# A change to a kernel

A Trainium2 kernel in raw Bass. Each change is traced through the code before it is run; then its result is given, and at the end why.

## The inputs

The reference program's inputs, by name, type and shape:

~~~text
x: float32 [8, 128, 128]
ctx_768: float32 [8, 128, 96]
L0_attn_W_in: float32 [128, 684]
L0_attn_W_out: float32 [256, 128]
L0_attn_dt_bias: float32 [4]
L0_attn_D_param: float32 [4]
L0_attn_Bn_g: float32 [64]
L0_attn_Bn_b: float32 [64]
L0_attn_Cn_g: float32 [64]
L0_attn_Cn_b: float32 [64]
L0_xattn_w_q: float32 [128, 1024]
L0_xattn_w_kv: float32 [96, 2048]
L0_xattn_w_out: float32 [1024, 128]
L0_xattn_b_out: float32 [128]
L0_ffn_w1: float32 [8, 512, 128]
L0_ffn_w2: float32 [8, 128, 256]
L0_ffn_router_w: float32 [8, 128]
L1_attn_W_qkv: float32 [384, 128]
L1_attn_b_qkv: float32 [384]
L1_attn_W_out: float32 [128, 128]
L1_attn_b_out: float32 [128]
L1_xattn_Wq: float32 [128, 1024]
L1_xattn_Wk: float32 [96, 1024]
L1_xattn_Wv: float32 [96, 1024]
L1_xattn_Wo: float32 [1024, 128]
L1_xattn_bo: float32 [128]
L1_xattn_q_down: float32 [128, 32]
L1_xattn_q_up: float32 [32, 1024]
L1_xattn_q_alpha: float32 [1]
L1_xattn_k_down: float32 [96, 32]
L1_xattn_k_up: float32 [32, 1024]
L1_xattn_k_alpha: float32 [1]
L1_xattn_v_down: float32 [96, 32]
L1_xattn_v_up: float32 [32, 1024]
L1_xattn_v_alpha: float32 [1]
L1_xattn_o_down: float32 [1024, 32]
L1_xattn_o_up: float32 [32, 128]
L1_xattn_o_alpha: float32 [1]
L1_xattn_Wk_ipa: float32 [96, 1024]
L1_xattn_Wv_ipa: float32 [96, 1024]
L1_ffn_w_router: float32 [128, 8]
L1_ffn_w_gating: float32 [128, 8]
L1_ffn_w_gate: float32 [8, 128, 512]
L1_ffn_w_up: float32 [8, 128, 512]
L1_ffn_w_down: float32 [8, 512, 128]
~~~

## The kernel

This version passes the check below. Parts that the changes do not touch are left out, as marked.

~~~python
from contextlib import ExitStack
import numpy as np
import concourse.bass as bass
from concourse import mybir
F32 = mybir.dt.float32
BF16 = mybir.dt.bfloat16
F32R = mybir.dt.float32r
ALU = mybir.AluOpType
ACT = mybir.ActivationFunctionType
AX = mybir.AxisListType.X
P = 128
NB = 8
D = 128
# ... lines 14 to 22 left out
NE = 8
# ... lines 24 to 50 left out
        self.bank = [ctx.enter_context(nc.psum_tensor(f"bank{n}", [P, 512], F32)) for n in range(8)]
        self.x = sb("x", [P, NB + 1, D])
        self.ctx_t = sb("ctx_t", [DC, NB + 1, P])
        self.ident = sb("ident", [P, P])
# ... lines 55 to 182 left out
    upper, strict, after = (sb(n, [P, P]) for n in ("upper", "strict", "after"))
# ... lines 184 to 189 left out
        self.pg = pg
# ... lines 191 to 272 left out
        self.pg, self.KS = pg, P - IPA if layer else P
# ... lines 274 to 302 left out
class MixSteps:
    NI = NB * IPA
    def __init__(self, pg, ctx, start, last_banks):
        self.pg, self.w, self.start = pg, pg.cross_w[1], start
# ... lines 307 to 319 left out
        self.before = {u: uses[i - 2] for i, u in enumerate(uses) if i >= 2 and u not in self.own_bank}
# ... lines 321 to 336 left out
    def tensor_product(self, pe, c, h):
# ... lines 338 to 340 left out
        ps = self.bank(u)
# ... lines 342 to 358 left out
    def tensor_wq_t(self, pe, h):
# ... lines 360 to 362 left out
        for t in range(4):
            mm = self.pg.nc.tensor.transpose(self.bank(u)[:, t * P:(t + 1) * P], self.w["q"][:, (4 * h + t) * P:(4 * h + t + 1) * P],
                                             self.pg.ident[:, :])
        mm.then_inc(self.ready, 1)
    def tensor_keys(self, pe, n, h):
        pg, u = self.pg, f"K{n}{h}"
# ... lines 369 to 374 left out
    def tensor_x(self, pe):
        self.free_bank(pe, "x")
        pe.wait_ge(self.xn_ready, 2)
        for n in range(2):
            mm = self.pg.nc.tensor.transpose(self.bank("x")[:, n * P:(n + 1) * P], self.start.xn[n][:, :], self.pg.ident[:, :])
# ... lines 380 to 506 left out
        V, (st, mv, ve, _) = self.pg.nc.vector, self.start.norm
# ... lines 508 to 561 left out
def state_space_project(pg, fold0, zx, br, logd, past, now, upper, strict, after):
# ... lines 563 to 565 left out
    with ExitStack() as ctx:
        (var_ready, rstd_ready, xn_ready, xt_ready, xt_copied, zx_ready, small_ready, zx_copied,
         small_copied, bc_var_ready, bc_rstd_ready, masks0, masks_done, order_sem, sp_in, sp_exp, sp_one, sp_ln, sg_done,
         phase_in, phase_ready, trig_in, trig_done, adt_ready, dec_done, shift_in, shifted, silu_done, sel_done) = pg.sems("sp", (
            "var_ready rstd_ready xn_ready xt_ready xt_copied zx_ready small_ready zx_copied "
            "small_copied bc_var_ready bc_rstd_ready masks_zeroed masks_done order softplus_in softplus_exp softplus_one "
            "softplus_ln sigmoid_done phase_in phase_ready trig_in trig_done adt_ready decay_done shift_in shifted silu_done sel_done"))
        sb = lambda n, s: pg.sbuf("sp_" + n, s, ctx=ctx)
        w_in, gb, dtb, dpar = (pg.ssm[n] for n in ("w_in", "gb", "dtb", "dpar"))
# ... lines 575 to 606 left out
        def _(sp):
            pg.wait_loads(sp, "w_in")
# ... lines 609 to 636 left out
        def _(pe):
            for b in range(NB):
                pe.wait_ge(xn_ready, b + 1)
                nc.tensor.transpose(pg.bank[b // 4][:, (b % 4) * P:(b % 4 + 1) * P], xn[:, b, :],
                                    pg.ident[:, :]).then_inc(xt_ready, 1)
            fold0.tensor_transposes(pe)
            pg.wait_loads(pe, "w_in")
            for b in range(NB):
                pe.wait_ge(xt_copied, b // 4 + 1)
                if b >= 2:
                    pe.wait_ge(zx_copied, b - 1)
                nc.tensor.matmul(pg.bank[2 + b % 2][:, :], xt[:, b, :], w_in[:, 0:2 * DI],
# ... lines 649 to 654 left out
                nc.tensor.matmul(pg.bank[4 + b % 2][:, 0:NBC], xt[:, b, :], w_in[:, 2 * DI:],
# ... lines 656 to 676 left out
        def _(act):
            for h in range(2):
                fold0.scalar_context(act, h)
            for h in range(2):
                act.wait_ge(xt_ready, 4 * h + 4)
                nc.scalar.copy(xt[:, 4 * h:4 * h + 4, :].rearrange("p b l -> p (b l)"),
                               pg.bank[h][:, :]).then_inc(xt_copied, 1)
# ... lines 684 to 705 left out
            nc.scalar.activation(zx[:, :, 0:DI], zx[:, :, 0:DI], ACT.Silu).then_inc(silu_done, 1)
# ... lines 707 to 798 left out
def state_space_mix(pg, start, zx, br, logd, past, now, upper, strict, after):
    nc = pg.nc
    w_out = pg.ssm["w_out"]
    with ExitStack() as ctx:
        steps = MixSteps(pg, ctx, start, (pg.bank[2], pg.bank[3], pg.bank[0]))
        (rl_first, rl_in, bct_ready, bct_copied, cb_ready, lg_ready, cbm_done, e_done, g_done, xs_done, own_done, y_ready,
         summed, y_done, yt_ready, yt_copied, o_ready, x_done) = pg.sems("sm", (
            "first_triangles rl_in bct_ready bct_copied cb_ready decay_sum_ready cb_masked decay_done mix_ready xs_done own_done y_ready "
# ... lines 807 to 812 left out
        bc_ps, lg_ps, y_ps = pg.bank[0:2], pg.bank[2:4], pg.bank[4:6]
        out_ps = y_ps
# ... lines 815 to 832 left out
        def _(pe):
            def transpose_bc(n, p):
                for k in range(2):
                    nc.tensor.transpose(bc_ps[p][0:NS, k * P:(k + 1) * P], br[:, n, k, :], pg.ident[:, :]).then_inc(bct_ready, 1)
# ... lines 837 to 852 left out
            def turn(j, p, ahead, nxt):
# ... lines 854 to 857 left out
                for h in range(SH):
                    mm = nc.tensor.matmul(y_ps[p][:, h * NS:(h + 1) * NS], g[p][:, h, :], xs[p][:, h, :],
                                          start=True, stop=True)
                mm.then_inc(y_ready, 1)
# ... lines 862 to 866 left out
                for t in range(2):
                    mm = nc.tensor.transpose(y_ps[p][:, DI + t * P:DI + (t + 1) * P], y[p][:, t * P:(t + 1) * P],
                                             pg.ident[:, :])
# ... lines 870 to 882 left out
        def _(act):
# ... lines 884 to 894 left out
            def turn(j, p, ahead, nxt):
# ... lines 896 to 899 left out
                nc.scalar.copy(yt[p][:, :, :].rearrange("p t l -> p (t l)"), y_ps[p][:, DI:2 * DI]).then_inc(yt_copied, 1)
# ... lines 901 to 907 left out
        def _(dve):
# ... lines 909 to 925 left out
            def turn(j, p, ahead, nxt):
                t = t1[p][:, :, :].rearrange("p h n -> p (h n)")
                dve.wait_ge(y_ready, j + 1)
                dve.wait_ge(own_done, j + 1)
                V.tensor_tensor(t, y_ps[p][:, 0:DI], t, ALU.add).then_inc(summed, 1)
# ... lines 931 to 987 left out
def cross_attention(pg, layer, side, ffn, start):
# ... lines 989 to 992 left out
    with ExitStack() as ctx:
# ... lines 994 to 1058 left out
        before = {u: max([count[v] for v in uses[:i] if bank_of(v) == bank_of(u)], default=0) for i, u in enumerate(uses)}
# ... lines 1060 to 1138 left out
        def _(pe):
# ... lines 1140 to 1142 left out
            def x_transpose(n):
                if n < NB:
                    free_bank(("x", n, 0))
                    pe.wait_ge(xn_ready, n + 1 - DONE)
                    mm = nc.tensor.transpose(proj[0][:, 0:P], xn[n % 2][:, :], pg.ident[:, :])
# ... lines 1148 to 1260 left out
            def image_transpose(n):
                free_bank(("p", n, 0))
                pe.wait_ge(p2_ready, n + 1)
                nc.tensor.transpose(proj[0][0:NH * IPA, 0:P], s2[n % 2][:, :, :].rearrange("p h k -> p (h k)"),
                                    pg.ident[:, :]).then_inc(proj_ready, 1)
# ... lines 1266 to 1558 left out
class ImageProducts:
    def __init__(self, pg, ctx):
        self.pg, self.w = pg, pg.cross_w[1]
# ... lines 1562 to 1564 left out
        self.ps = self.vt_ps = pg.bank[6]
    def tensor_keys(self, pe):
        for t in range(NT):
            mm = self.pg.nc.tensor.matmul(self.ps[:, t * 64:(t + 1) * 64], self.w["wq_t"][:, t, :],
                                          self.w["img2"][1][:, t, :, :].rearrange("p g n -> p (g n)"), start=True, stop=True)
        mm.then_inc(self.qk_ready, 1)
    def tensor_values(self, pe):
        pe.wait_ge(self.qk_copied, 1)
        for t in range(NT):
            mm = self.pg.nc.tensor.matmul(self.ps[:, t * 64:(t + 1) * 64], self.w["o"][:, t, :],
                                          self.w["img2"][0][:, t, :, :].rearrange("p g n -> p (g n)"), start=True, stop=True)
        mm.then_inc(self.vw_ready, 1)
    def tensor_transposes(self, pe, half):
# ... lines 1578 to 1580 left out
        for b in range(4 * half, 4 * half + 4):
            mm = self.pg.nc.tensor.transpose(self.vt_ps[0:NH * IPA, (b % 4) * P:(b % 4 + 1) * P],
                                             self.vwb[:, b, :, :].rearrange("p h k -> p (h k)"), self.pg.ident[:, :])
        mm.then_inc(self.vt_ready, 1)
    def scalar_keys(self, act):
        act.wait_ge(self.qk_ready, 1)
        self.pg.nc.scalar.mul(self.w["qk_image"][:, :, :].rearrange("p b (h k) -> p b h k", k=IPA),
                              self.ps[:, :].rearrange("p (h b k) -> p b h k", h=NH, b=NB), HD ** -0.5).then_inc(self.qk_copied, 1)
    def scalar_values(self, act):
        act.wait_ge(self.vw_ready, 1)
        self.pg.nc.scalar.copy(self.vwb[:, :, :, :], self.ps[:, :].rearrange("p (h b k) -> p b h k", h=NH, b=NB)).then_inc(self.vw_copied, 1)
# ... lines 1592 to 1595 left out
class FoldSteps:
    KS = P - IPA
    def __init__(self, pg, start, first_banks, last_banks):
        self.pg, self.start, self.banks, self.last_banks, self.w = pg, start, first_banks, last_banks, pg.cross_w[1]
# ... lines 1600 to 1613 left out
        self.before = {(u, b): ([v for v, c in last[:i] if c == b] or [None])[-1] for i, (u, b) in enumerate(last)}
# ... lines 1615 to 1642 left out
    def tensor_values_t(self, pe, k, weights_copied):
# ... lines 1644 to 1647 left out
        for t in range(4 * k, 4 * k + 4):
            mm = self.pg.nc.tensor.transpose(self.bank(f"wv_t{k}")[:, (t % 4) * P:(t % 4) * P + DC], self.w["v"][:, t * P:(t + 1) * P],
                                             self.pg.ident[0:DC, 0:DC])
# ... lines 1651 to 1670 left out
    def tensor_x(self, pe, maxima_read, count):
        pe.wait_ge(maxima_read, count)
        pe.wait_ge(self.xn_ready, 2)
        for n in range(2):
            mm = self.pg.nc.tensor.transpose(self.bank("x")[:, n * P:(n + 1) * P], self.start.xn[n][:, :], self.pg.ident[:, :])
# ... lines 1676 to 1737 left out
        V, (st, mv, ve, _) = self.pg.nc.vector, self.start.norm
# ... lines 1739 to 1762 left out
def self_attention(pg, start):
# ... lines 1764 to 1769 left out
    with ExitStack() as ctx:
        (wt_ready, zeroed, wt_copied, bias_scaled, var_ready, rstd_ready, norm_order, xn_ready, xt_ready, xt_copied,
         q_ready, k_ready, v_ready, q_copied, k_copied, v_added, s_ready, s_read, nm_ready, nmt_ready, nmt_copied,
         st_ready, bias_added, exp_done, av_ready, av_copied, avt_ready, rinv_done, o_done, ot_ready, ot_copied,
         out_ready, bo_added, x_done) = pg.sems("sa", (
            "wt_ready zeroed wt_copied bias_scaled var_ready rstd_ready norm_order xn_ready xt_ready xt_copied "
# ... lines 1776 to 1791 left out
        xt_ps, nmt_ps = q_ps[:, 0:P], q_ps[:, P:P + P // 2].bitcast(BF16)[:, 0:P]
# ... lines 1793 to 1803 left out
        def _(pool):
# ... lines 1805 to 1811 left out
            def gather(n):
                for k in range(2):
                    nc.gpsimd.indirect_dma_start(gathered[:, n, k, :], None, pg.moe_y,
                                                 bass.IndirectOffsetOnAxis(ap=pg.moe_index[:, n, k:k + 1], axis=0)).then_inc(pg.moe_gathered[n], 16)
            for k in range(SparseFeedForward.OUT):
                pool.wait_ge(pg.moe_y_out[k], 16 * len(range(k, SparseFeedForward.TILES, SparseFeedForward.OUT)))
# ... lines 1818 to 1835 left out
        def _(pe):
            def x_transpose(n):
# ... lines 1838 to 1842 left out
                nc.tensor.transpose(xt_ps, xn[n % 2][:, :], pg.ident[:, :]).then_inc(xt_ready, 1)
            def project_q(n):
                pe.wait_ge(xt_copied, n + 1)
# ... lines 1846 to 1880 left out
            def max_transpose(n):
                pe.wait_ge(nm_ready, 2 * n + 2)
                pe.wait_ge(xt_copied, min(n + 3, NB))
# ... lines 1884 to 1921 left out
            def values_transpose(j):
                pe.wait_ge(av_copied, j + 1)
                pe.wait_ge(k_copied, min(j + 3, NB))
                for c in range(NCH):
                    mm = nc.tensor.transpose(avt[:, c * P:(c + 1) * P], av_sb[:, c * P:(c + 1) * P], pg.ident[:, :])
                mm.then_inc(avt_ready, 1)
            def out_transpose(j):
                pe.wait_ge(o_done, j + 1)
                pe.wait_ge(v_added, min(j + 4, NB))
                nc.tensor.transpose(ot_ps, on[:, :], pg.ident[:, :]).then_inc(ot_ready, 1)
# ... lines 1932 to 1937 left out
            for k in range(4):
                nc.tensor.transpose(score_t[0][:, k * P:(k + 1) * P], w_nat[:, k, :], pg.ident[:, :]).then_inc(wt_ready, 1)
            steps.tensor_values_t(pe, 0, wt_copied)
            image.tensor_keys(pe)
            steps.tensor_values_t(pe, 1, wt_copied)
# ... lines 1943 to 1947 left out
            pe.wait_ge(wt_copied, 3)
# ... lines 1949 to 2012 left out
        def _(act):
            def copy_xt(n):
                act.wait_ge(xt_ready, n + 1)
                if n >= 2:
                    act.wait_ge(v_ready, n - 1)
                nc.scalar.copy(xt[n % 2][:, :], xt_ps).then_inc(xt_copied, 1)
# ... lines 2019 to 2037 left out
            nc.scalar.mul(wqk[:, 0, :, 0:W], heads(0), SCALE).then_inc(wt_copied, 1)
            nc.scalar.copy(wqk[:, 1, :, 0:W], heads(1)).then_inc(wt_copied, 1)
            nc.scalar.copy(wvo[:, :, :].rearrange("p t d -> p (t d)"), score_t[0][:, 2 * P:4 * P]).then_inc(wt_copied, 1)
# ... lines 2041 to 2089 left out
        def _(dve):
# ... lines 2091 to 2105 left out
            def norm_apply(n):
                dve.wait_ge(rstd_ready, n + 1)
                if n >= 2:
                    dve.wait_ge(xt_ready, n - 1)
# ... lines 2110 to 2211 left out
class FeedForward:
    EARLY = NB - 2
    def __init__(self, pg, layer, ctx, side):
        self.pg, self.layer = pg, layer
# ... lines 2216 to 2219 left out
        (self.router_in, self.norm_order, self.var_ready, self.rstd_ready, self.xn_ready, self.xt_ready, self.xt_copied,
         self.low_ready, self.router_t_ready, self.router_t_copied, self.lg_ready, self.lg_read, self.sub_done, self.e_done,
         self.ones_done, self.lower_done, self.order_sem) = pg.sems(f"rt{layer}", (
            "weights_in norm_order var_ready rstd_ready xn_ready xt_ready xt_copied low_ready weights_transposed weights_copied "
            "logits_ready logits_read shifted exp_done ones_done lower_done order"))
        (self.w_in_even, self.w_in_odd, self.wt_ready, self.down_copied, self.w_high, self.w_low, self.gu_ready, self.act_done,
         self.h_done, self.y_ready, self.x_done) = pg.sems(f"ex{layer}", (
            "even_weights_in odd_weights_in weights_transposed down_copied weights_high weights_low gate_up_ready "
            "act_done h_done y_ready x_done"))
# ... lines 2229 to 2240 left out
    def sync_load(self, sp, e):
        a, p = self.pg.a, e % 2
        w_in = (self.w_in_even, self.w_in_odd)[p]
        if self.layer:
            sp.dma_start(self.gate_up[p][:, 0, :], a["L1_ffn_w_gate"][e]).then_inc(w_in, 16)
            sp.dma_start(self.gate_up[p][:, 1, :], a["L1_ffn_w_up"][e]).then_inc(w_in, 16)
            sp.dma_start(self.down[p][:, :, :], a["L1_ffn_w_down"][e].rearrange("(t p) d -> p t d", p=P)).then_inc(w_in, 16)
        else:
            sp.dma_start(self.w1[p][:, :, :], a["L0_ffn_w1"][e].rearrange("(t p) d -> p t d", p=P)).then_inc(w_in, 16)
            sp.dma_start(self.w2[p][:, :], a["L0_ffn_w2"][e]).then_inc(w_in, 16)
# ... lines 2251 to 2263 left out
        V = self.pg.nc.vector
# ... lines 2265 to 2272 left out
    def vector_apply(self, dve, b):
        dve.wait_ge(self.rstd_ready, b + 1)
        if b >= 2:
            dve.wait_ge(self.xt_copied, b - 1)
        self.pg.nc.vector.tensor_scalar(self.xn[b % 2][:, :], self.pg.x[:, b, :], self.mv[:, b, 0:1], self.rs[:, b:b + 1],
                                        ALU.subtract, ALU.mult).then_inc(self.xn_ready, 1)
    def tensor_transpose(self, pe, b, dst, ready):
        pe.wait_ge(self.xn_ready, b + 1)
        self.pg.nc.tensor.transpose(dst, self.xn[b % 2][:, :], self.pg.ident[:, :]).then_inc(ready, 1)
    def scalar_copy(self, act, b, src, ready, count, read):
        act.wait_ge(ready, count)
        self.pg.nc.scalar.copy(self.xt[:, b, :], src).then_inc(self.xt_copied, 1)
        self.pg.nc.scalar.copy(self.xs[0][:, b * P:(b + 1) * P], src).then_inc(read, 1)
    def gpsimd_low(self, pool, b, read, count):
        pool.wait_ge(self.xt_copied, b + 1)
# ... lines 2288 to 2290 left out
    def tensor_early_weights(self, pe, k, bank, ready):
        if k == 0:
            self.wait_weights(pe, 0)
            for t in range(2 * self.FT):
                mm = self.pg.nc.tensor.transpose(bank[:, t * P:(t + 1) * P], self.w1[0][:, t, :], self.pg.ident[:, :])
        else:
            for t in range(self.FT):
                mm = self.pg.nc.tensor.transpose(bank[:, t * P:(t + 1) * P], self.w2[0][:, t * P:(t + 1) * P], self.pg.ident[:, :])
# ... lines 2299 to 2318 left out
    def late_buffers(self, ctx, side, o, qk, vo):
# ... lines 2320 to 2331 left out
        bank = self.pg.bank
        self.y_ps, self.gate_ps, self.up_ps, self.wt_ps = bank[0:2], bank[2:2 + BK], bank[2 + BK:2 + 2 * BK], bank[6:8]
        self.lg_ps, self.router_ps = self.y_ps[1][:, 128:128 + NB * K * NE], self.y_ps[0][:, 128:128 + NE]
        self.xt_ps = [self.y_ps[b - self.EARLY][:, 0:P] for b in range(self.EARLY, NB)]
# ... lines 2336 to 2345 left out
    def sync(self, sp, early_ready, early_count):
        for e in range(2, NE):
            if self.layer:
                sp.wait_ge(self.y_ready, 2 * e - 2)
# ... lines 2350 to 2354 left out
    def gpsimd(self, pool):
# ... lines 2356 to 2363 left out
        if self.layer:
            for e in range(1, NE):
                if e >= 2:
                    pool.wait_ge(self.y_ready, 2 * e - 2)
# ... lines 2368 to 2371 left out
    def tensor(self, pe, last_sum):
        pg, layer, nc, K, FT, EARLY, BK = self.pg, self.layer, self.pg.nc, self.K, self.FT, self.EARLY, self.BK
        PER, TB, F = 2 * FT, HALF // P, FT * P
        xt, xs, w_router, down, high, low, h = self.xt, self.xs, self.w_router, self.down, self.high, self.low, self.h
        y_ps, gate_ps, up_ps, wt_ps, lg_ps, xt_ps = self.y_ps, self.gate_ps, self.up_ps, self.wt_ps, self.lg_ps, self.xt_ps
        wt_ready, w_low, gu_ready, h_done, y_ready, x_done = (self.wt_ready, self.w_low, self.gu_ready, self.h_done, self.y_ready,
                                                              self.x_done)
        down_copied, lg_read, lg_ready, late_copied, xt_copied, low_ready = (
            self.down_copied, self.lg_read, self.lg_ready, self.late_copied, self.xt_copied, self.low_ready)
        def transpose_weights(e):
# ... lines 2382 to 2386 left out
            for t in range(2 * FT):
                mm = nc.tensor.transpose(wt_ps[0][:, t * P:(t + 1) * P], self.w1[p][:, t, :], pg.ident[:, :])
            mm.then_inc(wt_ready, 1)
            for t in range(FT):
                mm = nc.tensor.transpose(wt_ps[1][:, t * P:(t + 1) * P], self.w2[p][:, t * P:(t + 1) * P], pg.ident[:, :])
            mm.then_inc(wt_ready, 1)
        def hidden(e, n, t):
            p, k = e % 2, PER * e + n * FT + t
            if k >= BK:
                pe.wait_ge(h_done, k - BK + 1)
            cols = slice(n * HALF, (n + 1) * HALF)
            for g, ps in enumerate((gate_ps, up_ps)):
                for q, (wp, xp) in enumerate(((low, 0), (high, 1), (high, 0))):
                    mm = nc.tensor.matmul(ps[k % BK][:, :], wp[p][:, g, t * P:(t + 1) * P], xs[xp][:, cols],
                                          start=(q == 0), stop=(q == 2))
            mm.then_inc(gu_ready, 1)
        def output(e, n):
            p = e % 2
            pe.wait_ge(h_done, PER * e + (n + 1) * FT)
            if e:
                pe.wait_ge(x_done, 2 * e - 1 + n)
            elif n:
                pe.wait_ge(lg_read, K)
            for b in range(TB):
                for t in range(FT):
                    mm = nc.tensor.matmul(y_ps[n][:, b * D:(b + 1) * D], h[n][:, t, b * P:(b + 1) * P],
                                          down[p][:, t, :], start=(t == 0), stop=(t == FT - 1))
            mm.then_inc(y_ready, 1)
# ... lines 2415 to 2419 left out
        for t in range(FT):
# ... lines 2421 to 2423 left out
            if t == 0:
                pe.wait_ge(last_sum, 7)
                self.tensor_transpose(pe, NB - 2, xt_ps[0], self.xt_ready)
        if not layer:
            transpose_weights(1)
        self.tensor_transpose(pe, NB - 1, xt_ps[1], self.xt_ready)
        if not layer:
            pe.wait_ge(late_copied, 1)
            nc.tensor.transpose(self.router_ps, self.w_nat[:, :], pg.ident[0:NE, 0:NE]).then_inc(self.router_t_ready, 1)
# ... lines 2433 to 2440 left out
        for n in range(2):
            output(0, n)
        for e in range(1, NE):
# ... lines 2444 to 2454 left out
            for n in range(2):
                output(e, n)
    def scalar(self, act):
        pg, layer, nc, K, FT, EARLY, BK = self.pg, self.layer, self.pg.nc, self.K, self.FT, self.EARLY, self.BK
        PER, TB, F = 2 * FT, HALF // P, FT * P
        s, high, down, lg = self.s, self.high, self.down, self.lg
        gate_ps, wt_ps, xt_ps = self.gate_ps, self.wt_ps, self.xt_ps
        wt_ready, down_copied, w_high, gu_ready, act_done, h_done, y_ready = (
            self.wt_ready, self.down_copied, self.w_high, self.gu_ready, self.act_done, self.h_done, self.y_ready)
        late_copied, sub_done, e_done = self.late_copied, self.sub_done, self.e_done
        def weights_high(e):
            p = e % 2
            if layer:
                self.wait_weights(act, e)
                if e >= 2:
                    act.wait_ge(y_ready, 2 * e - 2)
                nc.scalar.copy(high[p][:, :, :], self.gate_up[p][:, :, :]).then_inc(w_high, 1)
            else:
                act.wait_ge(wt_ready, 2 * e - 1)
                if e >= 2:
                    act.wait_ge(y_ready, 2 * e - 2)
# ... lines 2476 to 2478 left out
        def silu(e, k):
            i = PER * e + k
            act.wait_ge(gu_ready, i + 1)
            if i >= BK:
                act.wait_ge(h_done, i - BK + 1)
            nc.scalar.activation(s[i % BK][:, :], gate_ps[i % BK][:, :], ACT.Silu).then_inc(act_done, 1)
        def copy_late(b):
            self.scalar_copy(act, b, xt_ps[b - EARLY], self.xt_ready, b - EARLY + 1, late_copied)
# ... lines 2487 to 2507 left out
    def vector(self, dve):
        pg, layer, nc, K, FT, EARLY, BK = self.pg, self.layer, self.pg.nc, self.K, self.FT, self.EARLY, self.BK
# ... lines 2510 to 2512 left out
        y_ps, up_ps, lg_ps = self.y_ps, self.up_ps, self.lg_ps
        lg_ready, lg_read, sub_done, e_done, act_done, h_done, y_ready, x_done = (
            self.lg_ready, self.lg_read, self.sub_done, self.e_done, self.act_done, self.h_done, self.y_ready, self.x_done)
        order_sem = self.order_sem
        o, V = Order(dve, order_sem), nc.vector
# ... lines 2518 to 2550 left out
        def product(e, k):
            i = PER * e + k
            dve.wait_ge(act_done, i + 1)
            if e and k % FT == 0:
                dve.wait_ge(y_ready, 2 * e - 1 + k // FT)
            V.tensor_tensor(h[k // FT][:, k % FT, :], s[i % BK][:, :], up_ps[i % BK][:, :], ALU.mult).then_inc(h_done, 1)
        def add(e, n):
            dve.wait_ge(y_ready, 2 * e + n + 1)
            if e:
                dve.wait_ge(x_done, 2 * e + n - 1)
            for b in range(TB):
                ins = V.scalar_tensor_tensor(pg.x[:, n * TB + b, :], y_ps[n][:, b * D:(b + 1) * D],
# ... lines 2563 to 2566 left out
        for e in range(NE):
            for k in range(PER):
                if e == 0 and not layer and k == FT:
                    self.weights_low(dve, V, 1)
                product(e, k)
# ... lines 2572 to 2574 left out
                router_shift()
                router_weights()
                if not layer:
                    keep_two_largest()
            for n in range(2):
                add(e, n)
# ... lines 2581 to 2587 stand in the diff
        (self.router_in, self.weights_in, self.norm_order, self.var_ready, self.rstd_ready, self.xn_ready, self.consts, self.consts_done,
         self.zeroed, self.zero_in, self.order_sem, self.mask_ready, self.before_done, self.index_ready) = pg.sems("rt0", (
            "weights_in expert_weights_in norm_order var_ready rstd_ready xn_ready constants constants_done zeroed zeros_in order "
            "mask_ready before_done index_ready"))
        (self.wt_ready, self.wt_copied, self.late_xt, self.late_copied, self.late_lg, self.late_lg_copied, self.counts_ready,
# ... lines 2593 to 2601 stand in the diff
        some = lambda k, n, s, dt=F32: [sb(f"{n}{p}", s, dt) for p in range(k)]
        self.st, self.mv, self.ve, self.rs = sb("st", [P, NB, 6]), sb("mv", [P, NB, 2]), sb("ve", [P, NB]), sb("rs", [P, NB])
        self.xn, self.xt = some(4, "xn", [P, D]), some(2, "xt", [P, P])
        self.w_router = sb("w_router", [P, NE])
        self.wt = sb("wt", [P, NE * self.WEIGHT])
        self.lg, self.spare = sb("lg", [P, NB, NE]), sb("spare", [P, 1])
        self.chosen, self.mask, self.before = sb("chosen", [P, NB, 2, NE]), sb("mask", [P, NB, NE], BF16), sb("before", [P, NB, NE], BF16)
# ... lines 2609 to 2613 left out
        self.upto = sb("upto", [1, NE, NE])
        self.tile_no = sb("tile_no", [1, self.TILES])
        self.filled, self.tiles, self.ends = sb("filled", [1, NE, NE]), sb("tiles", [1, NE]), sb("ends", [1, NE])
        self.past, self.past_tiles = sb("past", [1, self.TILES, NE]), sb("past_tiles", [1, self.TILES, NE])
        self.expert, self.skipped = sb("expert", [1, self.TILES]), sb("skipped", [1, self.TILES])
# ... lines 2619 to 2625 stand in the diff
        natural = self.pg.vo0[:, 0:3, :, :].rearrange("p b h e -> p (b h e)")
        self.w1 = natural[:, 0:NE * 4 * D].rearrange("p (e t d) -> p e t d", e=NE, t=4)
        self.w2 = natural[:, NE * 4 * D:NE * 6 * D].rearrange("p (e i) -> p e i", e=NE)
        self.exps, self.sums = qk[0][:, 0, 0:NB * NE].rearrange("p (b e) -> p b e", b=NB), qk[0][:, 1, 0:NB]
# ... lines 2630 to 2636 stand in the diff
            sp.dma_start(self.w_router[:, :], a["L0_ffn_router_w"].rearrange("e d -> d e")).then_inc(self.router_in, 16)
        sp.wait_ge(self.zeroed, 1)
        for table in (pg.moe_x, pg.moe_y):
            rows = table.rearrange("(p k r) d -> p k (r d)", p=P, k=8)
            for k in range(8):
                sp.dma_start(rows[:, k, :], self.wt[:, 0:self.BLOCKS * D // 8]).then_inc(self.zero_in, 16)
    def sync(self, sp, av_ready, count):
        a, pg = self.pg.a, self.pg
# ... lines 2645 to 2649 left out
        row = self.table_values(self.row_table, mybir.EngineType.SP, (self.BLOCKS - 1) * P)
        for k in range(4):
            sp.wait_ge(self.scattered[k], 64)
        for i in range(self.IN):
            self.load_tile(sp, i, row[i])
        for i in range(self.TILES):
            if i + self.IN < self.TILES:
                sp.wait_ge(self.xt_ready, i + 1)
                self.load_tile(sp, i + self.IN, row[i + self.IN])
            sp.wait_ge(self.y_copied, i + 1)
            sp.dma_start(pg.moe_y[bass.ds(row[i], P), :], self.y[i % self.OUT]).then_inc(pg.moe_y_out[i % self.OUT], 16)
    def table_values(self, table, engine, top):
        _, values = self.pg.nc.values_load_multi_w_load_instructions(
            table[0:1, 0:self.TILES], engines=[engine], min_val=0, max_val=top,
            skip_runtime_bounds_check_because="VectorE clamps every entry of the table")
        return values
    def load_tile(self, sp, i, row):
        sp.dma_start(self.x_in[i % self.IN], self.pg.moe_x[bass.ds(row, P), :]).then_inc(self.tile_in[i % self.IN], 16)
    def vector_stats(self, dve, b):
        V = self.pg.nc.vector
# ... lines 2670 to 2683 left out
    def tensor_transpose(self, pe, b, dst, ready):
        pe.wait_ge(self.xn_ready, b + 1)
        self.pg.nc.tensor.transpose(dst, self.xn[b % 4][:, :], self.pg.ident[:, :]).then_inc(ready, 1)
# ... lines 2687 to 2695 left out
        V = self.pg.nc.vector
# ... lines 2697 to 2701 left out
        V = self.pg.nc.vector
# ... lines 2703 to 2710 left out
        V = self.pg.nc.vector
# ... lines 2712 to 2715 left out
        with self.pg.nc.allow_low_precision(reason="whole numbers below 2 ** 24, one of eight is not zero"):
# ... lines 2717 to 2723 left out
    def gpsimd_constants(self, pool):
        g = self.pg.nc.gpsimd
        g.memset(self.wt[:, 0:self.BLOCKS * D // 8], 0.0).then_inc(self.zeroed, 1)
# ... lines 2727 to 2735 left out
        g.iota(self.tile_no[:, :], pattern=[[1, self.TILES]], base=0, channel_multiplier=0, **iota).then_inc(self.consts_done, 1)
# ... lines 2737 to 2751 left out
    def gpsimd_scatter(self, pool, b, places=(0, 1)):
        g, pg = self.pg.nc.gpsimd, self.pg
# ... lines 2754 to 2757 left out
        for k in places:
            g.indirect_dma_start(pg.moe_x, bass.IndirectOffsetOnAxis(ap=pg.moe_index[:, b, k:k + 1], axis=0), self.xn[b % 4][:, :],
# ... lines 2760 to 2769 left out
    def tensor_weights(self, pe, k, exp_done):
# ... lines 2771 to 2773 left out
        if k >= 2:
            pe.wait_ge(self.wt_copied, k - 1)
        for t in range(4):
            src = self.w1[:, k, t, :] if k < NE else self.w2[:, 2 * (k - NE) + t // 2, (t % 2) * P:(t % 2 + 1) * P]
            mm = self.pg.nc.tensor.transpose(self.w_ps[k % 2][:, t * P:(t + 1) * P], src, self.pg.ident[:, :])
        mm.then_inc(self.wt_ready, 1)
    def tensor(self, pe, exp_done):
        pg, nc = self.pg, self.pg.nc
        b6, b7 = NB - 2, NB - 1
        weights = lambda k: self.tensor_weights(pe, k, exp_done)
        position = lambda ps: ps[:, 0:NE]
# ... lines 2785 to 2806 left out
        offset = self.table_values(self.weight_table, mybir.EngineType.PE, (NE - 1) * self.WEIGHT)
        def x_transpose(i):
            pe.wait_ge(self.tile_in[i % self.IN], 16 * (i // self.IN + 1))
            if i >= 2:
                pe.wait_ge(self.xt_copied, i - 1)
# ... lines 2812 to 2847 stand in the diff
        def weights(k):
            act.wait_ge(self.wt_ready, k + 1)
            ps = self.w_ps[k % 2]
            if k < NE:
                ins = nc.scalar.copy(self.wt[:, k * self.WEIGHT:k * self.WEIGHT + 4 * P], ps[:, :])
            else:
                wt = self.wt[:, :].rearrange("p (e w) -> p e w", e=NE)
                ins = nc.scalar.copy(wt[:, 2 * (k - NE):2 * (k - NE) + 2, 4 * P:], ps[:, :].rearrange("p (e i) -> p e i", e=2))
            ins.then_inc(self.wt_copied, 1)
# ... lines 2857 to 2862 left out
        for k in range(9, 12):
            weights(k)
        act.wait_ge(self.sub_done, 1)
        nc.scalar.activation(self.exps, self.exps, ACT.Exp).then_inc(self.e_done, 1)
        nc.scalar.activation(self.spare[:, :], self.pg.zero[:, :], ACT.Silu).then_inc(self.preloaded, 1)
# ... lines 2868 to 2886 stand in the diff
            eng.wait_ge(self.pg.moe_y_out[i % self.OUT], 16 * (i // self.OUT))
        copy(self.y[i % self.OUT], self.y_ps[i % 2][:, 0:D]).then_inc(self.y_copied, 1)
    def vector(self, dve):
        pg, V = self.pg, self.pg.nc.vector
        b6, b7 = NB - 2, NB - 1
# ... lines 2892 to 2909 left out
        n = self.TILES
# ... lines 2911 to 2918 left out
        o.after(V.tensor_reduce(self.expert[:, :], self.past[:, :, :], AX, ALU.add))
        V.tensor_scalar(self.weight_table[:, 0:n], self.expert[:, :], NE - 1.0, float(self.WEIGHT), ALU.min, ALU.mult).then_inc(self.table_ready, 1)
        o.mark(V.tensor_reduce(self.skipped[:, :], self.past_tiles[:, :, :], AX, ALU.add))
        o.after(V.scalar_tensor_tensor(self.expert[:, :], self.expert[:, :], float(NE), self.tile_no[:, :], ALU.mult, ALU.add))
        o.after(V.tensor_tensor(self.expert[:, :], self.expert[:, :], self.skipped[:, :], ALU.subtract))
        V.tensor_scalar(self.row_table[:, 0:n], self.expert[:, :], float(self.BLOCKS - 1), float(P), ALU.min, ALU.mult).then_inc(self.table_ready, 1)
        o.after(V.tensor_reduce(self.mx[:, :], self.lg[:, :, :], AX, ALU.max))
# ... lines 2926 to 2944 stand in the diff
                o.after(V.tensor_tensor(self.shares, self.chosen[:, :, :, :], bc(self.exps.unsqueeze(2), [P, NB, 2, NE]), ALU.mult))
                o.mark(V.reciprocal(self.sums, self.sums))
                o.after(V.tensor_reduce(pg.moe_weight[:, :, :], self.shares, AX, ALU.add))
                V.tensor_tensor(pg.moe_weight[:, :, :], pg.moe_weight[:, :, :], bc(self.sums.unsqueeze(2), [P, NB, 2]),
                                ALU.mult).then_inc(pg.moe_weighted, 1)
class TransposedFeedForward(FeedForward):
# ... lines 2951 to 2958 left out
    def late_buffers(self, ctx, side, o, qk, vo):
# ... lines 2960 to 2971 left out
        flat = [t[:, :, :].rearrange("p h d -> p (h d)") for t in vo]
        self.cw_all = [flat[0][:, 1024 * k:1024 * (k + 1)] for k in range(2)]
        self.acc, self.cw_t = flat[1][:, 0:1024], flat[1][0:NE, 1024:2048]
        bank = self.pg.bank
        self.y_ps, self.gate_ps, self.up_ps, misc = bank[0:2], bank[2:4], bank[4:7], bank[7]
        self.xt_ps, self.lg_ps, self.cwt_ps = [misc[:, 0:P], misc[:, P:2 * P]], misc[:, 2 * P:3 * P], misc[0:NE, :]
# ... lines 2978 to 3045 left out
        nc, V = self.pg.nc, self.pg.nc.gpsimd
# ... lines 3047 to 3063 left out
    def tensor(self, pe, last_sum):
        pg, nc, K = self.pg, self.pg.nc, self.K
        FT, PER, N, LAG, TB = self.FT, self.PER, self.N, self.LAG, HALF // P
        xs, (dh, dl) = self.xs, self.down_parts
        def hidden(i):
# ... lines 3069 to 3072 left out
            for g, ps in enumerate((self.gate_ps[i % 2], self.up_ps[i % 3])):
                if g == 0 and i >= 2:
                    pe.wait_ge(self.act_done, i - 1)
                if g == 1 and i >= 3:
                    pe.wait_ge(self.h_done, i - 2)
                for q, (wp, xp) in enumerate(((self.low, 0), (self.high, 1), (self.high, 0))):
                    mm = nc.tensor.matmul(ps[:, :], wp[p][:, g, t * P:(t + 1) * P], xs[xp][:, cols], start=(q == 0), stop=(q == 2))
            mm.then_inc(self.gu_ready, 1)
        def output(i):
            e, n, t = self.split(i)
            p = e % 2
            if i % PER == 0:
                pe.wait_ge(self.d_low, e + 1)
            if e and t == 0:
                pe.wait_ge(self.scaled, 2 * e - 1 + n)
            pe.wait_ge(self.split_done, i + 1)
            for q, (wp, hp) in enumerate(((dl, self.h_high), (dh, self.h_low), (dh, self.h_high))):
                mm = nc.tensor.matmul(self.y_ps[n][:, :], wp[p][:, t, :], hp[i % 4], start=(t == 0 and q == 0), stop=(t == FT - 1 and q == 2))
            mm.then_inc(self.out_done, 1)
# ... lines 3092 to 3097 left out
        def transpose_weights(n):
# ... lines 3099 to 3102 left out
            for b in range(TB):
                mm = nc.tensor.transpose(self.cwt_ps[:, b * P:(b + 1) * P], self.cw[:, n * TB + b, :], pg.ident[:, :])
            mm.then_inc(self.cwt_ready, 1)
        def turn_back(m, part):
            b0, n = self.turns[m]
            for b in range(n):
                cols = slice((b0 + b) % TB * P, ((b0 + b) % TB + 1) * P)
                src = self.tmp[b0 // TB][:, cols] if part else self.acc[:, (b0 + b) * P:(b0 + b + 1) * P]
                mm = nc.tensor.matmul(self.turned_ps[m][:, b * P:(b + 1) * P], src, pg.ident[:, :], start=(part == 0 and b == 0),
# ... lines 3112 to 3117 left out
        self.tensor_transpose(pe, NB - 2, self.xt_ps[0], self.xt_ready)
        hidden(2)
        pe.wait_ge(self.late_copied, 1)
        self.tensor_transpose(pe, NB - 1, self.xt_ps[1], self.xt_ready)
        hidden(3)
        logits()
        output(0)
        pe.wait_ge(self.low_ready, NB)
        for i in range(4, N):
            hidden(i)
            output(i - LAG)
            if i in (6, 7):
                transpose_weights(i - 6)
        output(N - 3)
# ... lines 3132 to 3135 left out
        for i in range(N - 2, N):
            output(i)
# ... lines 3138 to 3143 left out
    def scalar(self, act):
        nc, N, PER = self.pg.nc, self.N, self.PER
        s, lg = self.s, self.lg
        def silu(i):
# ... lines 3148 to 3150 left out
            nc.scalar.activation(s[i % 4], self.gate_ps[i % 2][:, :], ACT.Silu).then_inc(self.act_done, 1)
        def high(i):
            act.wait_ge(self.h_done, i + 1)
# ... lines 3154 to 3156 left out
        def copy_late(b):
            self.scalar_copy(act, b, self.xt_ps[b - self.EARLY], self.xt_ready, b - self.EARLY + 1, self.late_copied)
# ... lines 3159 to 3184 left out
    def vector(self, dve):
        pg, V, K, N, FT, PER = self.pg, self.pg.nc.vector, self.K, self.N, self.FT, self.PER
        s, lg, mx, sm, pr, total = self.s, self.lg, self.mx, self.sm, self.pr, self.total
        o = Order(dve, self.order_sem)
        def product(i):
            dve.wait_ge(self.act_done, i + 1)
            V.tensor_tensor(s[i % 4], s[i % 4], self.up_ps[i % 3][:, :], ALU.mult).then_inc(self.h_done, 1)
# ... lines 3192 to 3194 left out
        def scale(e, n):
# ... lines 3196 to 3200 left out
            V.tensor_tensor(self.tmp[n] if e else self.acc[:, cols], self.y_ps[n][:, :], self.cw_all[e % 2][:, cols],
                            ALU.mult).then_inc(self.scaled, 1)
        def scale_last():
# ... lines 3204 to 3206 left out
            for m in range(2):
                cols = slice(HALF // 2 * m, HALF // 2 * (m + 1))
                V.tensor_tensor(self.tmp[1][:, cols], self.y_ps[1][:, cols], self.cw_all[(NE - 1) % 2][:, HALF:][:, cols],
# ... lines 3210 to 3236 left out
        product(0)
        self.vector_apply(dve, NB - 1)
        for i in range(1, N):
            if i == N - 1:
                scale(NE - 1, 0)
            product(i)
# ... lines 3243 to 3256 left out
def routed_rows(pg, ctx):
    blocks, sparse = SparseFeedForward.BLOCKS, SparseFeedForward
    pg.moe_x, pg.moe_y = (pg.nc.dram_tensor(f"moe_{n}_dram", (blocks * P, D), F32, kind="Internal").ap() for n in "xy")
    pg.moe_index, pg.moe_weight = pg.sbuf("moe_index", [P, NB, 2], mybir.dt.int32, ctx=ctx), pg.sbuf("moe_weight", [P, NB, 2], ctx=ctx)
    pg.moe_y_tile = pg.sbuf("moe_y_tile", [P, sparse.OUT, D], ctx=ctx)
    pg.moe_y_out = pg.sems("moe", " ".join(f"y_out{k}" for k in range(sparse.OUT)))
    pg.moe_gathered = pg.sems("moe", " ".join(f"gathered{b}" for b in range(NB)))
    (pg.moe_weighted,) = pg.sems("moe", "weighted")
# ... lines 3265 to 3267 left out
        pg = Program(nc, ctx, early_ctx, cross0_ctx, a, out)
# ... lines 3269 to 3313 left out
~~~

## The check

Each version is built for the chip and then run in the instruction-level simulator with its race detector on. The run must end, and the outputs must be finite and agree with the reference within bounds. A version can fail by a data race, a semaphore race, a deadlock, NaN or inf, wrong values, a read of memory that it has not written, or a refusal by the build. The simulator fills memory that was never written with NaN and refuses most reads of bytes that still belong to an earlier tile. The race detector takes semaphore waits and drains, with what follows from them, as order. Queue order serves between TensorE's matmuls and transposes, except in the row-tile case below; on another engine it does not order a compute instruction's write after an earlier compute instruction's read, whatever the distance. It also counts as data races, when nothing orders them, two engines on one PSUM bank and 32-partition quadrant, reads included; two matmuls from different row tiles of one tiling mode into one bank and quadrant; and two Pool instructions in which different Q7 cores both read or both write the same 16 partitions, the cores being counted from each operand's start partition. A wait on an engine's compute instruction covers its earlier compute instructions. Most reads of SBUF or PSUM bytes last written under another tensor's name are refused, padding included.

## Change 1, to the kernel above

~~~diff
--- before.py
+++ after.py
@@ -2581,7 +2581,7 @@
 class SparseFeedForward:
     BLOCKS = 72
     TILES = 23
-    IN, OUT = 6, 4
+    IN, OUT, HID = 6, 4, 3
     WEIGHT = 6 * P
     def __init__(self, pg, ctx, side):
         self.pg = pg
@@ -2593,9 +2593,9 @@
          self.preloaded, self.sub_done, self.e_done, self.table_ready, self.alibi_done) = pg.sems("rl0", (
             "weights_transposed weights_copied late_x_transposed late_x_copied late_logits late_logits_copied counts_ready "
             "preloaded shifted exp_done table_ready alibi_done"))
-        (self.xt_ready, self.xt_copied, self.hid_ready, self.silu_done, self.h_done, self.ht_ready, self.ht_copied, self.y_ready,
+        (self.xt_ready, self.xt_copied, self.gate_ready, self.up_ready, self.silu_done, self.ht_done, self.y_ready,
          self.y_copied) = pg.sems("ex0", (
-            "xt_ready xt_copied hidden_ready silu_done h_done h_transposed ht_copied y_ready y_copied"))
+            "xt_ready xt_copied gate_ready up_ready silu_done ht_done y_ready y_copied"))
         self.scattered = pg.sems("sc0", "scattered0 scattered1 scattered2 scattered3")
         self.tile_in = pg.sems("ti0", " ".join(f"tile_in{k}" for k in range(self.IN)))
         sb = lambda n, s, dt=F32: pg.sbuf(f"ff0_{n}", s, dt, ctx=ctx, side=side)
@@ -2619,7 +2619,7 @@
         self.row_table, self.weight_table = (sb(n, [1, self.TILES + 1], mybir.dt.int32) for n in ("row_table", "weight_table"))
     def late_buffers(self, ctx, side, o, qk, vo):
         flat = [t[:, :, :].rearrange("p h d -> p (h d)") for t in o]
-        self.s, self.h, self.ht = ([flat[0][:, 512 * i + 256 * k:512 * i + 256 * (k + 1)] for k in range(2)] for i in range(3))
+        self.s, self.ht = ([flat[0][:, 768 * i + 256 * k:768 * i + 256 * (k + 1)] for k in range(self.HID)] for i in range(2))
         self.x_in = [flat[1][:, P * k:P * (k + 1)] for k in range(self.IN)]
         self.x_t = [flat[1][:, P * k:P * (k + 1)] for k in range(self.IN, self.IN + 2)]
         self.y = [self.pg.moe_y_tile[:, k, :] for k in range(self.OUT)]
@@ -2630,7 +2630,7 @@
         self.shares = qk[0][:, 2, 0:2 * NB * NE].rearrange("p (b s e) -> p b s e", b=NB, s=2)
         bank = self.pg.bank
         self.w_ps, self.late_ps, self.late_x_ps, self.totals_ps = bank[3:5], bank[0], bank[5], bank[1]
-        self.xt_ps, self.hid_ps, self.ht_ps, self.y_ps = bank[0:2], bank[2:4], bank[6:8], bank[4:6]
+        self.xt_ps, self.hid_ps, self.y_ps = bank[0:2], (*bank[2:4], bank[6]), bank[4:6]
     def sync_early(self, sp):
         a, pg = self.pg.a, self.pg
         with pg.nc.allow_non_contiguous_dma("router weights"):
@@ -2812,36 +2812,31 @@
             nc.tensor.transpose(self.xt_ps[i % 2][:, 0:P], self.x_in[i % self.IN], pg.ident[:, :]).then_inc(self.xt_ready, 1)
         def hidden(i):
             pe.wait_ge(self.xt_copied, i + 1)
-            pe.wait_ge(self.wt_copied, 12)
-            if i >= 2:
-                pe.wait_ge(self.h_done, i - 1)
-            nc.tensor.matmul(self.hid_ps[i % 2][:, :], self.x_t[i % 2], self.wt[:, bass.ds(offset[i], 4 * P)], start=True,
-                             stop=True).then_inc(self.hid_ready, 1)
-        def h_transpose(i):
-            pe.wait_ge(self.h_done, i + 1)
-            if i >= 2:
-                pe.wait_ge(self.ht_copied, i - 1)
-            for t in range(2):
-                mm = nc.tensor.transpose(self.ht_ps[i % 2][:, t * P:(t + 1) * P], self.h[i % 2][:, t * P:(t + 1) * P], pg.ident[:, :])
-            mm.then_inc(self.ht_ready, 1)
+            if i == 0:
+                pe.wait_ge(self.wt_copied, 12)
+            if i >= self.HID:
+                pe.wait_ge(self.ht_done, i - self.HID + 1)
+            for t in range(4):
+                mm = nc.tensor.matmul(self.hid_ps[i % self.HID][:, t * P:(t + 1) * P], self.wt[:, bass.ds(offset[i] + t * P, P)],
+                                      self.x_t[i % 2], start=True, stop=True)
+                if t % 2:
+                    mm.then_inc(self.up_ready if t == 3 else self.gate_ready, 1)
         def output(i):
-            pe.wait_ge(self.ht_copied, i + 1)
+            pe.wait_ge(self.ht_done, i + 1)
             if i >= 2:
                 pe.wait_ge(self.y_copied, i - 1)
             for t in range(2):
-                mm = nc.tensor.matmul(self.y_ps[i % 2][:, 0:D], self.ht[i % 2][:, t * P:(t + 1) * P],
+                mm = nc.tensor.matmul(self.y_ps[i % 2][:, 0:D], self.ht[i % self.HID][:, t * P:(t + 1) * P],
                                       self.wt[:, bass.ds(offset[i] + (4 + t) * P, P)], start=(t == 0), stop=(t == 1))
             mm.then_inc(self.y_ready, 1)
         x_transpose(0)
-        for i in range(self.TILES + 2):
+        for i in range(self.TILES + 1):
             if i + 1 < self.TILES:
                 x_transpose(i + 1)
             if i < self.TILES:
                 hidden(i)
-            if 1 <= i <= self.TILES:
-                h_transpose(i - 1)
-            if i >= 2:
-                output(i - 2)
+            if i:
+                output(i - 1)
     def scalar(self, act):
         nc = self.pg.nc
         act.wait_ge(self.zero_in, 16 * 16)
@@ -2868,19 +2863,19 @@
         def copy_x(i):
             act.wait_ge(self.xt_ready, i + 1)
             if i >= 2:
-                act.wait_ge(self.hid_ready, i - 1)
+                act.wait_ge(self.up_ready, i - 1)
             nc.scalar.copy(self.x_t[i % 2], self.xt_ps[i % 2][:, 0:P]).then_inc(self.xt_copied, 1)
         copy_x(0)
-        for i in range(self.TILES + 2):
+        for i in range(self.TILES + 1):
             if i + 1 < self.TILES:
                 copy_x(i + 1)
             if i < self.TILES:
-                act.wait_ge(self.hid_ready, i + 1)
-                if i >= 2:
-                    act.wait_ge(self.h_done, i - 1)
-                nc.scalar.activation(self.s[i % 2], self.hid_ps[i % 2][:, 0:2 * P], ACT.Silu).then_inc(self.silu_done, 1)
-            if i >= 2:
-                self.copy_y(act, nc.scalar.copy, i - 2)
+                act.wait_ge(self.gate_ready, i + 1)
+                if i >= self.HID:
+                    act.wait_ge(self.ht_done, i - self.HID + 1)
+                nc.scalar.activation(self.s[i % self.HID], self.hid_ps[i % self.HID][:, 0:2 * P], ACT.Silu).then_inc(self.silu_done, 1)
+            if i:
+                self.copy_y(act, nc.scalar.copy, i - 1)
     def copy_y(self, eng, copy, i):
         eng.wait_ge(self.y_ready, i + 1)
         if i >= self.OUT:
@@ -2926,19 +2921,12 @@
         V.tensor_tensor(self.exps, self.lg[:, :, :], bc(self.mx[:, :].unsqueeze(2), [P, NB, NE]), ALU.subtract).then_inc(self.sub_done, 1)
         def product(i):
             dve.wait_ge(self.silu_done, i + 1)
-            if i >= 2:
-                dve.wait_ge(self.ht_ready, i - 1)
-            V.tensor_tensor(self.h[i % 2], self.s[i % 2], self.hid_ps[i % 2][:, 2 * P:4 * P], ALU.mult).then_inc(self.h_done, 1)
-        def copy_h(i):
-            dve.wait_ge(self.ht_ready, i + 1)
-            if i >= 2:
-                dve.wait_ge(self.y_ready, i - 1)
-            V.tensor_copy(self.ht[i % 2], self.ht_ps[i % 2][:, 0:2 * P]).then_inc(self.ht_copied, 1)
-        for i in range(n + 1):
-            if i < n:
-                product(i)
-            if i >= 1:
-                copy_h(i - 1)
+            dve.wait_ge(self.up_ready, i + 1)
+            if i >= self.HID:
+                dve.wait_ge(self.y_ready, i - self.HID + 1)
+            V.tensor_tensor(self.ht[i % self.HID], self.s[i % self.HID], self.hid_ps[i % self.HID][:, 2 * P:4 * P], ALU.mult).then_inc(self.ht_done, 1)
+        for i in range(n):
+            product(i)
             if i == 1:
                 dve.wait_ge(self.e_done, 1)
                 o.mark(V.tensor_reduce(self.sums, self.exps, AX, ALU.add))
~~~

### Trace

1. The hunks, in order.
- Constants: `HID = 3` is added.
- Semaphores: `hid_ready`, `h_done`, `ht_ready` and `ht_copied` go. `gate_ready`, `up_ready` and `ht_done` come. Tuple and string both hold seven names after this.
- `late_buffers`: `s` and `ht` get three slots of 256 columns each in `flat[0]`; `h` goes.
- Banks: `hid_ps` becomes banks 2, 3, 6; `ht_ps` (6, 7) goes.
- TensorE: `hidden` makes four matmuls with swapped operands, `h_transpose` is removed, `output` waits on `ht_done`, and the loop is one trip shorter.
- ScalarE: `copy_x` waits on `up_ready`, Silu waits on `gate_ready`, and `copy_y` lags by one.
- VectorE: `product` writes `ht` directly and `copy_h` is removed.

2. Names and space. The string "xt_ready xt_copied gate_ready up_ready silu_done ht_done y_ready y_copied" has eight names. The tuple has `xt_ready, xt_copied, gate_ready, up_ready, silu_done, ht_done, y_ready, y_copied`, also eight, which corrects the count in step 1. In `flat[0]` the old highest column was 512*2+256*2 = 1536; the new one is 768*1+256*3 = 1536. The `s` slots are 0..768 and the `ht` slots 768..1536, with no overlap. Nothing grows.

3. Does the arithmetic still hold? `matmul(out, lhsT, rhs)` gives lhsT.T @ rhs. `x_t` is [d, token] and the `wt` chunk is [d, 128 hidden units], so the output is [hidden, token]. For t = 0, 1 these are the gate units in columns 0..256; for t = 2, 3 the up units in 256..512. The product of column block t with block t+2 is the transposed hidden value for chunk t. `output` takes `self.ht[...][:, t * P:(t + 1) * P]` as lhsT, [hidden, token], against the down chunk at `offset[i] + (4 + t) * P`. The values are the same as before without the transpose. Each of the four matmuls has `start=True`; that clears the written bits of the bank, not the data, and none accumulates, so the earlier columns survive.

4. Operands. `self.wt[:, bass.ds(offset[i] + t * P, P)]` is now the stationary operand at a register offset, where before only moving operands had one. The Trainium skill does not forbid a register-held start address there; a refusal by the builder cannot be shown from the printed lines. The largest column is (NE-1)*768 + 512 = 5888, inside NE*768 = 6144. On VectorE, `product` has one PSUM input (`hid_ps`) and one in SBUF (`s`), which is legal.

5. First trip, TensorE against ScalarE. TensorE issues `x_transpose(0)`, `x_transpose(1)`, then `hidden(0)` after `xt_copied` 1 and `wt_copied` 12. Into bank 2 go t = 0 (0..128) and t = 1 (128..256), and t = 1 carries `mm.then_inc(... self.gate_ready, 1)`. Next t = 2 (256..384) and t = 3 (384..512) go into the same bank 2, on all 128 partitions, and t = 3 raises `up_ready`.
ScalarE runs `copy_x(0)`, `copy_x(1)`, then `act.wait_ge(self.gate_ready, i + 1)` with value 1, then Silu reading `self.hid_ps[0][:, 0:2 * P]`, bank 2, all four quadrants.
Is that read ordered with the t = 2 and t = 3 writes? The wait is met when t = 1 completes. Nothing on TensorE waits for `silu_done` between t = 1 and t = 2, and nothing on ScalarE waits for `up_ready` before Silu 0: `copy_x(1)` waits only for `xt_ready` 2, which `x_transpose(1)` raises before `hidden(0)`. The two accesses are unordered.

6. Do disjoint columns save it? The page on PSUM in the Trainium skill says that any two engines on one bank and quadrant at once collide, whichever columns they touch, and that the remedy is to guard by bank. The check counts this as a data race too. Bank 2 is a single 2 KiB bank holding all 512 fp32 columns, so gate and up share it. The failure stands.

7. Middle trip, i = 5, slot 5 % 3 = 2, bank 6. TensorE waits `ht_done` 3, so product(2), the last reader of that slot, is finished. ScalarE waits `gate_ready` 6 and `ht_done` 3. `copy_x(5)`, run in trip 4 before Silu 4, waits for `up_ready` 4, which covers hidden(3) only. Again t = 2, 3 of hidden(5) are unordered with Silu 5. The last trip, i = 22, slot 1, bank 3, is the same.

8. VectorE. `product(i)` waits `silu_done` i+1 and `up_ready` i+1, so it is after both TensorE's writes and ScalarE's read of the bank. For i = 3 it waits `y_ready` 1, so output(0) has read `ht[0]`. Silu 3 waits `ht_done` 1, so product(0) has read `s[0]`. These close.

9. `x_t` reuse: `copy_x(2)` waits `up_ready` 1, raised by the last of hidden(0)'s matmuls, which covers the earlier three. `xt_ps` reuse is held by `xt_copied` i-1. `y_ps[i % 2]` is held by `y_copied` i-1. All close.

10. Bank 6, first use by hidden(2). Formerly its first use here was after `h_done` 1. Now TensorE passes `output(0)`, with `pe.wait_ge(self.ht_done, 1)`, in trip 1 before hidden(2) in trip 2. That covers VectorE's earlier instructions as before.

11. Deadlock? Trip 1 on TensorE: `x_transpose(2)`, hidden(1), output(0) needs `ht_done` 1. ScalarE's Silu 0 precedes `copy_x(2)` and needs only `gate_ready` 1. VectorE's product(0) then runs, so output(0) runs, and `copy_y(0)` follows Silu 1. product(3) needs output(0), long issued. At the end, trip 23 runs output(22) and `copy_y(22)`. VectorE's wait for `e_done` is met before ScalarE's tile loop. No cycle appears. `gate_ready` and `up_ready` each have one incrementing engine, in order, so no semaphore race appears.

12. Weighing. Arithmetic, slots and counts hold. The one fault is certain by construction: Silu of tile 0 on bank 2 is released by the second matmul while the third and fourth write that bank, with no order between them, and all 23 tiles repeat it. A refusal over the dynamic stationary operand is only possible. The forecast is a data race by PSUM bank conflict between TensorE and ScalarE.

Verdict before the run: it fails with a data race (chance of passing: 4 in 100).

### Result

The version was refused by the build.

~~~text
AssertionError: a register-held lhsT / LDWEIGHTS address is not supported with float32 operands
  line 1138, in cross_attention: @block.tensor
  line 1326, in _: ffn.tensor(pe, last_sum if layer else exp_done)
  line 2837, in tensor: hidden(i)
  line 2820, in hidden: mm = nc.tensor.matmul(self.hid_ps[i % self.HID][:, t * P:(t + 1) * P], self.wt[:, bass.ds(offset[i] + t * P, P)],
~~~

## Trying a fix

The build stops at line 2820, called from `hidden(i)` at 2837. The change made `self.wt[:, bass.ds(offset[i] + t * P, P)]` the float32 stationary operand of `hidden`; before, it was the moving one. Step 4 left that refusal open. `output` has a static `ht` as lhsT. Transposed hidden values need the weights stationary, so the repair has to supply them at a fixed address. `copy_x(i)` can stage 512 columns into `w1`, which is free after `wt_copied` 12. Its wait for `up_ready` i - 1 protects two slots, and `xt_copied` i + 1 publishes the copy. Step 5 names a second fault: Silu 0 passes at `gate_ready` 1 while t = 2, 3 write bank 2. It has to wait for `up_ready` i + 1.

~~~diff
--- before.py
+++ after.py
@@ -2626,4 +2626,5 @@
         natural = self.pg.vo0[:, 0:3, :, :].rearrange("p b h e -> p (b h e)")
         self.w1 = natural[:, 0:NE * 4 * D].rearrange("p (e t d) -> p e t d", e=NE, t=4)
+        self.w_hid = [natural[:, 4 * P * k:4 * P * (k + 1)] for k in range(2)]
         self.w2 = natural[:, NE * 4 * D:NE * 6 * D].rearrange("p (e i) -> p e i", e=NE)
         self.exps, self.sums = qk[0][:, 0, 0:NB * NE].rearrange("p (b e) -> p b e", b=NB), qk[0][:, 1, 0:NB]
@@ -2818,5 +2819,5 @@
                 pe.wait_ge(self.ht_done, i - self.HID + 1)
             for t in range(4):
-                mm = nc.tensor.matmul(self.hid_ps[i % self.HID][:, t * P:(t + 1) * P], self.wt[:, bass.ds(offset[i] + t * P, P)],
+                mm = nc.tensor.matmul(self.hid_ps[i % self.HID][:, t * P:(t + 1) * P], self.w_hid[i % 2][:, t * P:(t + 1) * P],
                                       self.x_t[i % 2], start=True, stop=True)
                 if t % 2:
@@ -2861,8 +2862,12 @@
         nc.scalar.activation(self.exps, self.exps, ACT.Exp).then_inc(self.e_done, 1)
         nc.scalar.activation(self.spare[:, :], self.pg.zero[:, :], ACT.Silu).then_inc(self.preloaded, 1)
+        act.wait_ge(self.wt_copied, 12)
+        act.wait_ge(self.table_ready, 1)
+        offset = self.table_values(self.weight_table, mybir.EngineType.Activation, (NE - 1) * self.WEIGHT)
         def copy_x(i):
             act.wait_ge(self.xt_ready, i + 1)
             if i >= 2:
                 act.wait_ge(self.up_ready, i - 1)
+            nc.scalar.copy(self.w_hid[i % 2], self.wt[:, bass.ds(offset[i], 4 * P)])
             nc.scalar.copy(self.x_t[i % 2], self.xt_ps[i % 2][:, 0:P]).then_inc(self.xt_copied, 1)
         copy_x(0)
@@ -2871,5 +2876,5 @@
                 copy_x(i + 1)
             if i < self.TILES:
-                act.wait_ge(self.gate_ready, i + 1)
+                act.wait_ge(self.up_ready, i + 1)
                 if i >= self.HID:
                     act.wait_ge(self.ht_done, i - self.HID + 1)
~~~

Every lhsT in `hidden` is now static, and Silu starts only after all four matmuls on its bank. The two slots take columns 0 to 1024 of `natural`, so no space is added. ScalarE needs 23 offsets in registers, read after `table_ready` 1, which precedes `sub_done`, so no cycle arises. The main risks are a left-out user of `pg.vo0` during the tile loop, the register supply on ScalarE, and its dynamic source. Passing is more likely than not. Chance of passing: 71 in 100.

The patched version passed the check.

The run confirms a static lhsT in `hidden`, Silu's wait for `up_ready` and the two staging slots together, none alone; it was not on a chip. Both faults are cured for the check. Calling `w1` free after `wt_copied` 12 guessed that no left-out line uses that part of `pg.vo0` later. Silu no longer overlaps the up matmuls of its own tile, so the split is given up, and `gate_ready`, still raised, has no printed waiter and could go.

## Why change 1 failed

The builder's rule decides the case: a float32 lhsT needs an address that is not held in a register. The rule comes from the assertion, and the dtype from `sb`, whose default is `dt=F32`. Before the change the static `self.x_t[i % 2]` was lhsT and the weights at `offset[i]` were rhs, the form that `output` still has.

The race of step 5 was protected before by `hid_ready`: one matmul filled the bank, and Silu waited for it.

On a chip. The build refuses this version, so no program exists and nothing reaches a chip.

The trace in hindsight. Step 4 noticed that the weights at a register offset had become the stationary operand, then left the point at "a refusal by the builder cannot be shown", and step 12 ranked it as only possible. Step 12 was wrong to call the race "the one fault" and to forecast it as the result. Step 4 did not bring in the dtype, although `dt=F32` in `sb` was printed. A warning sign was also printed: both `hidden` before the change and `output` put the register offset on the rhs. A refusal while building comes before any race in the simulator, so it had to be weighed first.

Steps 5 to 7 named a second fault. By the printed waits it holds, but no run showed it: the first version was never simulated, and the patched version has Silu wait for `up_ready`.

Step 1's count of seven names was wrong; step 2's recount to eight was right.

To carry over. When a change swaps matmul operands, check whether a `bass.ds` offset taken from a register has landed on lhsT, and read that tensor's dtype: with float32 the builder refuses it. Settle such build rules before ranking races, since a refused build never reaches the race detector.
